# A change to a kernel

A Trainium2 kernel in Tile for eight cores. Each change is traced through the code before it is run; then its result is given, and at the end why.

## The inputs

From the reference program:

~~~python
kernel_name = 'mk_recurrent_d1_jaxref_r8_108117'
~~~

The reference program's inputs, by name, type and shape, before any split over the cores:

~~~text
L0_attn_x: bfloat16 [8, 512, 128]
L0_attn_Wq: bfloat16 [128, 128]
L0_attn_bq: bfloat16 [128]
L0_attn_Wdown: bfloat16 [128, 32]
L0_attn_bdown: bfloat16 [32]
L0_attn_Wup: bfloat16 [32, 256]
L0_attn_bup: bfloat16 [256]
L0_attn_Wout: bfloat16 [128, 128]
L0_attn_bout: bfloat16 [128]
L0_ffn_ln1_weight: bfloat16 [128]
L0_ffn_ln1_bias: bfloat16 [128]
L0_ffn_ln2_weight: bfloat16 [128]
L0_ffn_ln2_bias: bfloat16 [128]
L0_ffn_qkv_weight: bfloat16 [192, 128]
L0_ffn_proj_weight: bfloat16 [128, 128]
L0_ffn_router_weight: bfloat16 [128, 8]
L0_ffn_moe_w1: bfloat16 [8, 128, 256]
L0_ffn_moe_w2: bfloat16 [8, 256, 128]
~~~

## The kernel

This version passes the check below.

~~~python
import numpy as np
import ml_dtypes
from concourse import bass, mybir
from concourse import libnrt
BF = mybir.dt.bfloat16
F32 = mybir.dt.float32
HF = mybir.dt.float16
ACT = mybir.ActivationFunctionType
ALU = mybir.AluOpType
AX = mybir.AxisListType
EPS = 1e-05
CAP = 1280.0
NEG = -1.0e30
def input_shard_spec():
    return {"L0_attn_x": (None, ("core_a", "core_b", "hbm"), None)}
def _constants():
    p = np.arange(128)
    ident = np.eye(128, dtype=np.float32)
    same = p[:, None] // 32 == p[None, :] // 32
    strict = (same & (p[:, None] < p[None, :])).astype(np.float32)
    incl = (same & (p[:, None] <= p[None, :])).astype(np.float32)
    ind = np.zeros((128, 2, 8), np.float32)
    for sh in range(2):
        for s4 in range(4):
            ind[s4 * 32 : (s4 + 1) * 32, sh, sh * 4 + s4] = 1.0
    lo = np.zeros((4, 4, 8), np.float32)
    hi = np.zeros((4, 8, 8), np.float32)
    for s in range(4):
        lo[s, s + 1 :, :] = NEG
        hi[s, s + 5 :, :] = NEG
    mask = np.broadcast_to(np.concatenate([lo.reshape(-1), hi.reshape(-1)]), (128, 384))
    packed = np.concatenate([ident, strict, incl, ind.reshape(128, 16), mask], axis=1)
    pre = np.zeros((8, 64, 2, 128), np.float32)
    for c in range(8):
        for c2 in range(8):
            for s2 in range(8):
                for s in range(8):
                    if s2 < s or (s2 == s and c2 < c):
                        pre[c, c2 * 8 + s2, s // 4, (s % 4) * 32 : (s % 4 + 1) * 32] = 1.0
    return packed.astype(ml_dtypes.bfloat16), pre.reshape(8, 64, 256).astype(ml_dtypes.bfloat16)
def _routes(arm):
    rank = arm.logical % 8
    base = arm.logical - rank
    phys = [libnrt.logical_to_physical_core_id(base + r) for r in range(8)]
    masks = {r: libnrt.get_dma_mask_from_physical(phys[r], phys[0]) for r in range(1, 8)}
    return rank, libnrt.PhysicalAddress.from_phys(phys[0]), masks
def kernel(tc, ins, outs):
    nc = tc.nc
    out = outs[0]
    I = {k.replace("L0_", ""): v for k, v in ins.items()}
    packed_np, pre_np = _constants()
    packed_d = nc.inline_tensor(packed_np, name="packed_consts")
    pre_d = nc.inline_tensor(pre_np, name="prefix_masks")
    groups = [list(range(8))]
    isq = float(1.0 / np.sqrt(8.0))
    with (
        tc.sbuf_pool(name="sb", bufs=1) as sb,
        tc.psum_pool(name="psh", bufs=1) as psh,
        tc.psum_pool(name="psa", bufs=3) as psa,
        tc.psum_pool(name="psb", bufs=3) as psb,
    ):
        written_order = tc.manual_schedule(
            engines={mybir.EngineType.PE, mybir.EngineType.Activation, mybir.EngineType.DVE})
        written_order.__enter__()
        def T(shape, dt, name):
            return sb.tile(shape, dt, name=name)
        def A(shape, dt=F32):
            return psa.tile(shape, dt, tag="a", name="a")
        def B(shape, dt=F32):
            return psb.tile(shape, dt, tag="b", name="b")
        x = T([128, 4, 128], BF, "x")
        nc.sync.dma_start(
            out=x[:].rearrange("p (sh c) h -> p sh (c h)", sh=2),
            in_=I["attn_x"][:, :, :].rearrange("(sh s) (bh bl) h -> (s bh) sh (bl h)", sh=2, bl=2))
        cst = T([128, 784], BF, "cst")
        nc.scalar.dma_start(out=cst[:], in_=packed_d[:, :])
        ident = cst[:, 0:128]
        strict = cst[:, 128:256]
        incl = cst[:, 256:384]
        ind = cst[:, 384:400].rearrange("p (i s) -> p i s", i=2)
        mask_lo = cst[:, 400:528]
        mask_hi = cst[:, 528:784]
        wqkv = T([96, 2, 128], BF, "wqkv")
        nc.sync.dma_start(out=wqkv[:], in_=I["ffn_qkv_weight"][:, :].rearrange("(a o) h -> o a h", a=2))
        lnv = T([128, 4], BF, "lnv")
        for k, n in enumerate(["ffn_ln1_weight", "ffn_ln1_bias"]):
            nc.gpsimd.dma_start(out=lnv[:, k : k + 1], in_=I[n][:].unsqueeze(1))
        wdown = T([128, 32], BF, "wdown")
        nc.sync.dma_start(out=wdown[:], in_=I["attn_Wdown"][:, :])
        bdown = T([128, 1], BF, "bdown")
        nc.vector.memset(bdown[:], 1.0)
        nc.gpsimd.dma_start(out=bdown[0:32, :], in_=I["attn_bdown"][:].unsqueeze(1))
        wup = T([128, 256], BF, "wup")
        nc.gpsimd.memset(wup[:], 0.0)
        nc.sync.dma_start(out=wup[0:32, :], in_=I["attn_Wup"][:, :])
        nc.sync.dma_start(out=wup[32:33, :], in_=I["attn_bup"][:].unsqueeze(0))
        wq = T([128, 128], BF, "wq")
        nc.sync.dma_start(out=wq[:], in_=I["attn_Wq"][:, :])
        brow = T([128, 512], BF, "brow")
        nc.gpsimd.memset(brow[:], 0.0)
        nc.sync.dma_start(out=brow[0:1, 0:128], in_=I["attn_bq"][:].unsqueeze(0))
        wproj = T([128, 128], BF, "wproj")
        nc.sync.dma_start(out=wproj[:], in_=I["ffn_proj_weight"][:, :])
        for k, n in enumerate(["ffn_ln2_weight", "ffn_ln2_bias"]):
            nc.gpsimd.dma_start(out=lnv[:, k + 2 : k + 3], in_=I[n][:].unsqueeze(1))
        wr = T([128, 8], BF, "wr")
        nc.gpsimd.dma_start(out=wr[:], in_=I["ffn_router_weight"][:, :])
        w1 = T([128, 8, 256], BF, "w1")
        nc.sync.dma_start(out=w1[:], in_=I["ffn_moe_w1"][:, :, :].rearrange("e h f -> h e f"))
        pre = T([64, 2, 128], BF, "pre")
        pid = nc.gpsimd.partition_id()
        nc.gpsimd.dma_start(
            out=pre[:], in_=pre_d[bass.ds(pid, 1), :, :].rearrange("a k (i t) -> (a k) i t", i=2))
        w2 = T([128, 8, 2, 128], BF, "w2")
        nc.sync.dma_start(out=w2[:], in_=I["ffn_moe_w2"][:, :, :].rearrange("e (f a) h -> f e a h", a=2))
        wout = T([128, 128], BF, "wout")
        nc.sync.dma_start(out=wout[:], in_=I["attn_Wout"][:, :])
        bout = T([128, 128], BF, "bout")
        nc.sync.dma_start(out=bout[:], in_=I["attn_bout"][:].unsqueeze(0).to_broadcast([128, 128]))
        V, S, P, G = nc.vector, nc.scalar, nc.tensor, nc.gpsimd
        S.preload_act_table_set("natural_log_exp_and_others")
        wdT = T([128, 128], BF, "wdT")
        V.memset(wdT[:], 0.0)
        fill = T([128, 512], BF, "fill")
        V.memset(fill[:], 0.0)
        ones = T([128, 128], BF, "ones")
        V.memset(ones[:], 0.0)
        V.memset(ones[0:1, :], 1.0)
        eps1 = T([128, 2], F32, "eps1")
        V.memset(eps1[:, 0:1], EPS * EPS)
        V.memset(eps1[:, 1:2], EPS)
        iota8 = T([128, 4, 2, 8], F32, "iota8")
        G.iota(iota8[:], pattern=[[0, 8], [1, 8]], base=0, channel_multiplier=0, allow_small_or_imprecise_dtypes=True)
        idh = T([128, 128], HF, "idh")
        def warm(n, cols=512):
            warm_ps = B([128, cols])
            for _ in range(n):
                P.matmul(warm_ps[:], fill[:, 0:128], fill[:, 0:cols], start=True, stop=True)
        def mm(o, lhsT, rhs, start, stop):
            return P.matmul(o, lhsT, rhs, start=start, stop=stop, skip_group_check=True)
        def stats(src, n, name):
            st = T([128, n, 6], F32, name + "_st")
            mv = T([128, n, 2], F32, name + "_mv")
            for i in range(n):
                V.bn_stats(st[:, i, :], src[:, i, :])
            for i in range(n):
                V.bn_aggr(mv[:, i, :], st[:, i, :])
            return mv
        warm(7)
        S.copy(idh[:], ident)
        mv = stats(x, 4, "ln1")
        lv = T([128, 2, 4], F32, "lv")
        rs = T([128, 2, 4], F32, "rs")
        S.activation(lv[:, 0, :], mv[:, :, 1], ACT.Ln, bias=eps1[:, 0:1], scale=1.0 + EPS)
        S.activation(rs[:, 0, :], lv[:, 0, :], ACT.Exp, scale=-0.5)
        S.activation(lv[:, 1, :], mv[:, :, 1], ACT.Ln, bias=eps1[:, 1:2])
        S.activation(rs[:, 1, :], lv[:, 1, :], ACT.Exp, scale=-0.5)
        wt = T([128, 2, 192], BF, "wt")
        wtp = [A([128, 96], BF) for hh in range(2)]
        tv = [wtp[hh][:].rearrange("p (g c) -> p g c", g=2) for hh in range(2)]
        for hh in range(2):
            P.transpose(wtp[hh][:], wqkv[:, hh, :], ident[0:96, 0:96])
            S.copy(wt[:, hh, 0:64].rearrange("p (g c) -> p g c", g=2), tv[hh][:, :, 0:32])
            S.copy(wt[:, hh, 64:128].rearrange("p (g q d) -> p g q d", g=2, q=4),
                   tv[hh][:, :, 32:40].unsqueeze(2).to_broadcast([128, 2, 4, 8]))
        tpd = B([32, 128], BF)
        P.transpose(tpd[:], wdown[:], ident)
        S.copy(wdT[0:32, :], tpd[:])
        warm(1)
        wpn = T([128, 2, 128], BF, "wpn")
        for j in range(2):
            G.tensor_copy(wpn[:, :, j * 64 : (j + 1) * 64].rearrange("p a (d c) -> p a d c", d=8),
                          wproj[:].rearrange("p (a c d) -> p a d c", a=2, c=8))
        wp = T([128, 2, 2, 128], BF, "wp")
        G.memset(wp[:], 0.0)
        lnf = T([128, 4], F32, "lnf")
        xn = T([128, 4, 128], HF, "xn")
        xm = T([128, 4, 128], HF, "xm")
        lnT = T([128, 512], HF, "lnT")
        qk2 = T([128, 8, 128], HF, "qk2")
        v2 = T([128, 8, 8, 8], HF, "v2")
        def qk_heads(sh):
            pq = A([128, 4, 128])
            for s in range(4):
                for hh in range(2):
                    mm(pq[hh * 64 : (hh + 1) * 64, s, :], lnT[:, (sh * 4 + s) * 64 : (sh * 4 + s + 1) * 64],
                       wt[:, hh, 0:128], True, True)
            S.copy(qk2[:, sh * 4 : sh * 4 + 4, :], pq[:])
        wkv = T([128, 256], BF, "wkv")
        xnT = T([128, 512], BF, "xnT")
        for sh in range(2):
            tp = (A, B)[sh]([128, 256], HF)
            for bl in range(2):
                i = 2 * sh + bl
                V.tensor_scalar(xm[:, i, :], x[:, i, :], mv[:, i, 0:1], rs[:, 0, i : i + 1],
                                op0=ALU.subtract, op1=ALU.mult)
                P.transpose(tp[:].rearrange("h (s bl bh) -> h bl s bh", s=4, bl=2)[:, bl], xm[:, i, :], idh[:])
            if sh == 0:
                V.tensor_copy(lnf[:, 0:2], lnv[:, 0:2])
            S.activation(lnT[:, sh * 256 : (sh + 1) * 256], tp[:], ACT.Identity, bias=lnf[:, 1:2], scale=lnf[:, 0:1])
        for i in range(4):
            V.tensor_scalar(xn[:, i, :], x[:, i, :], mv[:, i, 0:1], rs[:, 1, i : i + 1],
                            op0=ALU.subtract, op1=ALU.mult)
        G.tensor_copy(lnf[:, 2:4], lnv[:, 2:4])
        pw = B([128, 2, 256])
        mm(pw[:, 0], wdT[:], wup[:], True, True)
        mm(pw[:, 1], bdown[:].to_broadcast([128, 128]), wup[:], True, True)
        def kv_weights(lo):
            for c, p, dst in ((0, 128, wkv[:, 0:256]), (1, 1, brow[0:1, 256:512])):
                pwv = pw[0:p, c].rearrange("p (g c) -> p g c", c=16)
                if lo:
                    S.copy(dst[:, 0:128].rearrange("p (g d) -> p g d", d=8), pwv[:, :, 0:8])
                else:
                    S.copy(dst[:, 128:256].rearrange("p (d g) -> p d g", d=8),
                           pwv[:, :, 8:16].rearrange("p g d -> p d g"))
        kv_weights(True)
        qk_heads(0)
        for hh in range(2):
            V.tensor_copy(wt[:, hh, 128:192].rearrange("p (d g q) -> p d g q", d=8, g=2),
                          tv[hh][:, :, 40:48].rearrange("p g d -> p d g").unsqueeze(3).to_broadcast([128, 8, 2, 4]))
        tp = B([128, 512], HF)
        for i in range(4):
            P.transpose(tp[:, i * 128 : (i + 1) * 128], xn[:, i, :], idh[:])
        V.tensor_copy(xnT[:], tp[:])
        qk_heads(1)
        def v_heads():
            pq = A([128, 8, 64])
            for s in range(8):
                for hh in range(2):
                    mm(pq[hh * 64 : (hh + 1) * 64, s, :], lnT[:, s * 64 : (s + 1) * 64], wt[:, hh, 128:192], True, True)
            S.copy(v2[:].rearrange("p t d h -> p t (d h)"), pq[:])
        st = {}
        def products(sh):
            nt, mask = ((4, mask_lo), (8, mask_hi))[sh]
            pr = T([128, 4, nt, 64], HF, f"pr2_{sh}")
            V.tensor_tensor(
                pr[:], qk2[:, sh * 4 : sh * 4 + 4, 0:64].unsqueeze(2).to_broadcast([128, 4, nt, 64]),
                qk2[:, 0:nt, 64:128].unsqueeze(1).to_broadcast([128, 4, nt, 64]), op=ALU.mult)
            st[sh] = (nt, mask, pr)
        def pair_scores(sh):
            nt, mask, pr = st[sh]
            sc = A([128, 4, nt, 8])
            scf = sc[:].rearrange("p s t h -> p (s t h)")
            mm(scf, ident, mask, True, False)
            for d in range(8):
                mm(scf, idh[:], pr[:].rearrange("p s t (h d) -> p (s t h) d", d=8)[:, :, d], False, d == 7)
            st[sh] = (nt, sc)
        def softmax(sh):
            nt, sc = st[sh]
            nm = T([128, 4, 8], BF, f"nm2_{sh}")
            V.tensor_reduce(nm[:], sc[:].rearrange("p s t h -> p s h t"), axis=AX.X, op=ALU.max, negate=True)
            mm(sc[:], ident, nm[:].unsqueeze(2).to_broadcast([128, 4, nt, 8]), False, True)
            e2 = T([128, 4, nt, 8], HF, f"e2_{sh}")
            S.activation(e2[:].rearrange("p s t h -> p (s t h)"), sc[:].rearrange("p s t h -> p (s t h)"),
                         ACT.Exp, scale=isq)
            st[sh] = (nt, e2)
        def denominator(sh):
            nt, e2 = st[sh]
            ao = A([128, 5, 64])
            zp = ao[:, 4, 0:32].rearrange("p (s h) -> p s h", h=8)
            for t in range(nt):
                mm(zp, idh[:], e2[:, :, t, :], t == 0, t == nt - 1)
            rz = T([128, 4, 8], F32, f"rz2_{sh}")
            S.activation(rz[:], zp, ACT.Ln)
            S.activation(rz[:], rz[:], ACT.Exp, scale=-1.0)
            st[sh] = (nt, e2, ao, rz)
        def values(sh, t0, t1):
            nt, e2, ao, rz = st[sh]
            for t in range(t0, t1):
                s0 = max(t - 4 * sh, 0)
                pv = T([128, 4 - s0, 8, 8], HF, f"pv{sh}_{t}")
                V.tensor_tensor(
                    pv[:], e2[:, s0:4, t, :].unsqueeze(2).to_broadcast([128, 4 - s0, 8, 8]),
                    v2[:, t].unsqueeze(1).to_broadcast([128, 4 - s0, 8, 8]), op=ALU.mult)
                mm(ao[:, s0:4, :], idh[:], pv[:].rearrange("p s d h -> p s (d h)"), t == 0, t == nt - 1)
        h1 = [psh.tile([128, 2, 128], F32, name=f"h1_{k}") for k in range(2)]
        xl = T([128, 4, 128], HF, "xl")
        l2T = T([128, 512], HF, "l2T")
        def project(sh):
            nt, e2, ao, rz = st[sh]
            aos = T([128, 4, 64], HF, f"aos{sh}")
            V.tensor_tensor(
                aos[:].rearrange("p s (d h) -> p s d h", d=8), ao[:, 0:4, :].rearrange("p s (d h) -> p s d h", d=8),
                rz[:].unsqueeze(2).to_broadcast([128, 4, 8, 8]), op=ALU.mult)
            aoT = T([128, 2, 128], HF, f"aoT{sh}")
            tp = A([128, 2, 128], HF)
            for m in range(2):
                P.transpose(tp[:, m, :], aos[:, 2 * m : 2 * m + 2, :].rearrange("p s c -> p (s c)"), idh[:])
            S.copy(aoT[:], tp[:])
            st[sh] = aoT
        def project_out(sh):
            aoT = st[sh]
            for s4 in range(4):
                for bl in range(2):
                    for hh in range(2):
                        c0 = hh * 64 + bl * 32
                        mm(h1[sh][s4 * 32 : (s4 + 1) * 32, bl, :], aoT[:, s4 // 2, c0 : c0 + 32],
                           wp[:, hh, s4 % 2, :], False, hh == 1)
        def ln2_stats(sh):
            mv2 = stats(h1[sh], 2, f"ln2{sh}")
            rb = T([128, 2], F32, f"rb{sh}")
            S.activation(rb[:], mv2[:, :, 1], ACT.Ln, bias=eps1[:, 1:2])
            S.activation(rb[:], rb[:], ACT.Exp, scale=-0.5)
            st[sh] = (mv2, rb)
        nmr = T([128, 2], F32, "nmr")
        def ln2_apply(sh):
            mv2, rb = st[sh]
            if sh == 0:
                V.scalar_tensor_tensor(nmr[:], mv2[:, :, 0], -1.0, rb[:], op0=ALU.mult, op1=ALU.mult)
            for i in range(2):
                if sh == 0:
                    S.activation(xl[:, i, :], h1[0][:, i, :], ACT.Identity, bias=nmr[:, i : i + 1], scale=rb[:, i : i + 1])
                else:
                    V.tensor_scalar(xl[:, 2 + i, :], h1[1][:, i, :], mv2[:, i, 0:1], rb[:, i : i + 1],
                                    op0=ALU.subtract, op1=ALU.mult)
        def ln2_transpose(sh):
            tp = A([128, 256], HF)
            for i in range(2):
                P.transpose(tp[:, i * 128 : (i + 1) * 128], xl[:, 2 * sh + i, :], idh[:])
            S.activation(l2T[:, sh * 256 : (sh + 1) * 256], tp[:], ACT.Identity, bias=lnf[:, 3:4], scale=lnf[:, 2:3])
        def logits(sh):
            lg = A([128, 2, 8])
            for i in range(2):
                mm(lg[:, i, :], l2T[:, (2 * sh + i) * 128 : (2 * sh + i + 1) * 128], wr[:], True, True)
            st[sh] = lg
        mx = T([128, 4, 8], F32, "mx")
        mi = T([128, 4, 8], mybir.dt.uint32, "mi")
        pick = T([128, 4, 2, 8], F32, "pick")
        sel = T([128, 2, 2, 8], BF, "sel")
        self_ = sel[:].rearrange("p a b e -> p (a b) e")
        def route(sh):
            lg = st[sh]
            for i in range(2):
                V.max(mx[:, 2 * sh + i, :], lg[:, i, :])
            for i in range(2):
                V.max_index(mi[:, 2 * sh + i, :], mx[:, 2 * sh + i, :], lg[:, i, :])
        def select():
            V.tensor_tensor(pick[:], iota8[:], mi[:, :, 0:2].unsqueeze(3).to_broadcast([128, 4, 2, 8]), op=ALU.is_equal)
            V.tensor_tensor(self_, pick[:, :, 0], pick[:, :, 1], op=ALU.add)
        q1 = T([128, 4, 128], BF, "q1")
        k1 = T([128, 4, 128], BF, "k1")
        v1 = T([128, 4, 128], BF, "v1")
        e1 = T([128, 4, 16, 9, 16], BF, "e1")
        rz1 = T([128, 4, 16], F32, "rz1")
        nm1 = T([128, 4, 16], BF, "nm1")
        pr1 = [T([128, 2048], BF, f"pr1_{i}") for i in range(4)]
        every = [pr1[k][:].rearrange("p (r f) -> p r f", r=8) for k in range(2)]
        av = T([128, 4, 128], BF, "av")
        def heads(dst, w, c, evac=True):
            pq = B([128, 4, 128])
            mm(pq[:], ones[:], brow[:, c : c + 128].unsqueeze(1).to_broadcast([128, 4, 128]), True, False)
            for i in range(4):
                mm(pq[:, i, :], xnT[:, i * 128 : (i + 1) * 128], w, False, i == 3)
            if evac:
                S.copy(dst[:], pq[:])
            return pq
        def qk(eng, i, h0, h1_):
            n = h1_ - h0
            eng.tensor_tensor(
                pr1[i][:, h0 * 128 : h1_ * 128].rearrange("p (h g d) -> p h g d", h=n, g=16),
                q1[:, i, h0 * 8 : h1_ * 8].rearrange("p (h d) -> p h d", d=8).unsqueeze(2).to_broadcast([128, n, 16, 8]),
                k1[:, i, :].rearrange("p (g d) -> p g d", d=8).unsqueeze(1).to_broadcast([128, n, 16, 8]),
                op=ALU.mult)
        sc1 = {}
        def fold_products(i):
            v = pr1[i][:].rearrange("p (c d) -> p c d", d=8)
            G.tensor_tensor(v[:, :, 0:4], v[:, :, 0:4], v[:, :, 4:8], op=ALU.add)
        def scores(i, d0, d1):
            first = i // 2 not in sc1
            if first:
                sc1[i // 2] = B([128, 2, 256])
            for d in range(d0, d1):
                mm(sc1[i // 2][:, i % 2, :], ident, pr1[i][:].rearrange("p (c d) -> p c d", d=8)[:, :, d],
                   first and d == 0, False)
        def soft1(k):
            sc = sc1[k]
            t = slice(2 * k, 2 * k + 2)
            V.tensor_reduce(nm1[:, t, :], sc[:].rearrange("p i (h g) -> p i h g", g=16), axis=AX.X, op=ALU.max, negate=True)
            mm(sc[:], ident, nm1[:, t, :].rearrange("p i h -> p (i h)").unsqueeze(2).to_broadcast([128, 32, 16]),
               False, True)
            return S.activation(e1[:, t, :, 8, :].rearrange("p i h g -> p (i h) g"),
                                sc[:].rearrange("p i (h g) -> p (i h) g", g=16), ACT.Exp, scale=isq)
        def weigh(eng, i, h0=0, h1_=16):
            n = h1_ - h0
            eng.tensor_tensor(
                e1[:, i, h0:h1_, 0:8, :], e1[:, i, h0:h1_, 8:9, :].to_broadcast([128, n, 8, 16]),
                v1[:, i, :].rearrange("p (d g) -> p d g", d=8).unsqueeze(1).to_broadcast([128, n, 8, 16]),
                op=ALU.mult)
        oc1 = {}
        e1p = T([128, 4, 144, 8], BF, "e1p")
        def fold(eng, i):
            v = e1[:, i].rearrange("p h d g -> p (h d) g")
            eng.tensor_tensor(e1p[:, i], v[:, :, 0:8], v[:, :, 8:16], op=ALU.add)
        quarter = set()
        def fold2(eng, i):
            eng.tensor_tensor(e1p[:, i, :, 0:4], e1p[:, i, :, 0:4], e1p[:, i, :, 4:8], op=ALU.add)
            quarter.add(i)
        def gather1(i):
            k = i // 2
            first = k not in oc1
            if first:
                oc1[k] = B([128, 2, 144])
            n = 4 if i in quarter else 8
            for g in range(n):
                mm(oc1[k][:, i % 2, :], ident, e1p[:, i, :, g], first and g == 0, not first and g == n - 1)
        def divide1(k):
            t = slice(2 * k, 2 * k + 2)
            rz = rz1[:, t, :].rearrange("p i h -> p (i h)")
            o = oc1[k][:].rearrange("p i (h d) -> p (i h) d", d=9)
            V.reciprocal(rz, o[:, :, 8])
            V.tensor_tensor(av[:, t, :].rearrange("p i (h d) -> p (i h) d", d=8), o[:, :, 0:8],
                            rz.unsqueeze(2).to_broadcast([128, 32, 8]), op=ALU.mult)
        avT = T([128, 512], BF, "avT")
        so = T([128, 4, 128], BF, "so")
        def output_transpose():
            tp = B([128, 512], BF)
            for i in range(4):
                P.transpose(tp[:, i * 128 : (i + 1) * 128], av[:, i, :], ident)
            V.tensor_copy(avT[:], tp[:])
        def output1():
            pso = B([128, 4, 128])
            for i in range(4):
                mm(pso[:, i, :], avT[:, i * 128 : (i + 1) * 128], wout[:], True, True)
            V.tensor_tensor(so[:], pso[:], bout[:].unsqueeze(1).to_broadcast([128, 4, 128]), op=ALU.add)
        gl = T([128, 2, 8, 2, 256], BF, "gl")
        w1v = w1[:].rearrange("p e (f a) -> p e a f", a=2)
        ov = out[:, :, :].rearrange("(sh s) (r bh bl) h -> sh s bh r (bl h)", sh=2, r=8, bl=2)
        w_ = T([128, 4, 8], F32, "w_")
        def fc1(k, e):
            f1 = A([128, 2, 256])
            for a in range(2):
                mm(f1[:, a, :], w1v[:, e, a, :], l2T[:, k * 256 : (k + 1) * 256], True, True)
            return S.activation(gl[:, k, e], f1[:], ACT.Gelu_apprx_tanh)
        f2s, fws = {}, {}
        def fc2(k, i, eg, e0=0, e1=4, banks=1):
            if e0 == 0:
                f2s[k, i, eg] = [(A if k else B)([128, 4 // banks, 128]) for _ in range(banks)]
            n = 4 // len(f2s[k, i, eg])
            for e in range(e0, e1):
                for a in range(2):
                    mm(f2s[k, i, eg][e // n][:, e % n, :], gl[:, k, eg * 4 + e, a, i * 128 : (i + 1) * 128],
                       w2[:, eg * 4 + e, a, :], a == 0, a == 1)
        def scale(k, i, eg, nv=4):
            f2 = f2s[k, i, eg]
            n = 4 // len(f2)
            fw = T([128, 4, 128], BF, f"fw{k}{eg}{i}")
            fws[k, i, eg] = fw
            w4 = w_[:, 2 * k + i, eg * 4 : eg * 4 + 4]
            if nv:
                V.tensor_tensor(fw[:, 0:nv], f2[0][:, 0:nv], w4[:, 0:nv].unsqueeze(2).to_broadcast([128, nv, 128]), op=ALU.mult)
            for e in range(nv, 4):
                S.activation(fw[:, e, :], f2[e // n][:, e % n, :], ACT.Copy, scale=w4[:, e : e + 1])
        def pair(eng, k, i, eg):
            fw = fws[k, i, eg]
            eng.tensor_tensor(fw[:, 0:2], fw[:, 0:2], fw[:, 2:4], op=ALU.add)
        def acc(k, i, eg, n=2):
            for e in range(n):
                mm(h1[k][:, i, :], ident, fws[k, i, eg][:, e, :], False, eg == 1 and e == n - 1)
        gate = T([128, 4, 128], BF, "gate")
        def silu(k, i0, i1):
            t = slice(2 * k + i0, 2 * k + i1)
            S.activation(gate[:, t, :], h1[k][:, i0:i1, :], ACT.Silu)
        def gated(k, i0, i1):
            t = slice(2 * k + i0, 2 * k + i1)
            V.tensor_tensor(gate[:, t, :], gate[:, t, :], so[:, t, :], op=ALU.mult)
        def residual(k, i0, i1):
            t = slice(2 * k + i0, 2 * k + i1)
            V.tensor_tensor(every[k][:, 0, i0 * 128 : i1 * 128], gate[:, t, :].rearrange("p i h -> p (i h)"),
                            x[:, t, :].rearrange("p i h -> p (i h)"), op=ALU.add)
        def store(k):
            for s in range(4):
                eng = nc.scalar if k and s % 2 else nc.sync
                eng.dma_start(out=ov[k, s], in_=every[k][s * 32 : (s + 1) * 32])
        heads(q1, wq[:], 0)
        heads(k1, wkv[:, 0:128], 256)
        v_heads()
        products(0)
        pair_scores(0)
        products(1)
        qk(G, 1, 8, 16)
        qk(G, 3, 0, 16)
        fold_products(3)
        kv_weights(False)
        for hh in range(2):
            tp = B([128, 128], BF)
            P.transpose(tp[:], wpn[:, hh, :], ident)
            S.copy(wp[0:64, hh, 0, :], tp[0:64, :])
            S.copy(wp[64:128, hh, 1, :], tp[64:128, :])
        pair_scores(1)
        softmax(0)
        v1_ps = heads(v1, wkv[:, 128:256], 384, False)
        qk(V, 0, 0, 16)
        denominator(0)
        softmax(1)
        for k in range(2):
            mm(h1[k][:], idh[:], xn[:, 2 * k : 2 * k + 2, :], True, False)
        scores(0, 0, 2)
        values(0, 0, 4)
        denominator(1)
        S.copy(v1[:], v1_ps[:])
        qk(V, 1, 0, 8)
        scores(0, 2, 4)
        values(1, 0, 2)
        scores(0, 4, 5)
        values(1, 2, 4)
        project(0)
        scores(0, 5, 6)
        values(1, 4, 6)
        scores(0, 6, 7)
        values(1, 6, 8)
        project_out(0)
        qk(V, 2, 0, 8)
        scores(0, 7, 8)
        scores(1, 0, 2)
        project(1)
        ln2_stats(0)
        scores(1, 2, 5)
        qk(V, 2, 8, 16)
        project_out(1)
        scores(1, 5, 8)
        ln2_apply(0)
        ln2_stats(1)
        scores(2, 0, 4)
        ln2_transpose(0)
        scores(2, 4, 6)
        soft1(0)
        scores(2, 6, 8)
        scores(3, 0, 4)
        logits(0)
        ln2_apply(1)
        ln2_transpose(1)
        weigh(G, 1, 8, 16)
        weigh(V, 0, 0, 2)
        last_exp = soft1(1)
        route(0)
        logits(1)
        warm(6, 256)
        route(1)
        select()
        pc = A([8, 8])
        for i in range(4):
            last_pc = mm(pc[:], ind[:, i // 2, :], sel[:, i // 2, i % 2, :], i == 0, i == 3)
        weigh(V, 0, 2, 6)
        cnt = T([8, 8], BF, "cnt")
        counted = V.tensor_copy(cnt[:], pc[:])
        S.preload_act_table_set("gelu_apprx_tanh_and_others")
        call = T([64, 8], BF, "call")
        exchange = tc.collective(replica_groups=groups, shared_outs=[call[:], pr1[0][:], pr1[1][:]], sems=3)
        cc = exchange.__enter__()
        inc = cc.remote_dma_broadcast_einops(call[:], cnt[:], remote_sem=cc.sems[0], repeat="R s e -> S (R s) e")
        sent = nc.cur_bb.bb.instructions[-1]
        cc.wait_inc(cc.sems[0], inc, acquire=[call[:]])
        after_sent = tc.issue_after(sent)
        after_sent.__enter__()
        dl = T([128, 4, 1], F32, "dl")
        th = T([128, 4, 1], F32, "th")
        w0 = T([128, 4, 8], F32, "w0")
        G.tensor_tensor(dl[:], mx[:, :, 0:1], mx[:, :, 1:2], op=ALU.subtract)
        G.tensor_tensor(w0[:], pick[:, :, 0], pick[:, :, 1], op=ALU.subtract)
        weigh(G, 2, 8, 16)
        rk = B([128, 2, 2, 8])
        mm(rk[:], strict, sel[:], True, False)
        mm(rk[:, :, 0, :], strict, sel[:, :, 1, :], False, False)
        mm(rk[:, :, 1, :], incl, sel[:, :, 0, :], False, False)
        weigh(V, 0, 6, 16)
        fold(V, 0)
        weigh(V, 1, 0, 8)
        fold(V, 1)
        fold2(G, 1)
        weigh(V, 2, 0, 8)
        fold(G, 2)
        fc1(0, 0)
        S.activation(th[:], dl[:], ACT.Tanh, scale=0.5)
        for e in range(1, 5):
            fc1(0, e)
        gather1(0)
        fc1(0, 5)
        fc2(0, 0, 0, 0, 1)
        V.scalar_tensor_tensor(w0[:], w0[:], 0.5, th[:].to_broadcast([128, 4, 8]), op0=ALU.mult, op1=ALU.mult)
        weigh(V, 3, 0, 4)
        V.scalar_tensor_tensor(w0[:], self_, 0.5, w0[:], op0=ALU.mult, op1=ALU.add)
        weigh(V, 3, 4, 16)
        fc1(0, 6)
        fc2(0, 0, 0, 1, 4)
        fc1(0, 7)
        for sh in range(2):
            mm(rk[:, sh], pre[:, sh, :], call[:].unsqueeze(1).to_broadcast([64, 2, 8]), False, sh == 1)
        V.scalar_tensor_tensor(w_[:], rk[:].rearrange("p a b e -> p (a b) e"), CAP, w0[:], op0=ALU.is_lt, op1=ALU.mult)
        fc1(1, 0)
        fc1(1, 1)
        gather1(1)
        divide1(0)
        fold(V, 3)
        scale(0, 0, 0)
        pair(G, 0, 0, 0)
        fold2(V, 2)
        fc1(1, 2)
        fc2(0, 1, 0, 0, 2)
        fc1(1, 3)
        fc2(0, 1, 0, 2, 4)
        fc1(1, 4)
        scale(0, 1, 0)
        pair(G, 0, 1, 0)
        fc1(1, 5)
        fc1(1, 6)
        gather1(3)
        fc1(1, 7)
        S.preload_act_table_set("silu_and_others")
        gather1(2)
        fc2(0, 0, 1)
        divide1(1)
        scale(0, 0, 1)
        pair(G, 0, 0, 1)
        fc2(0, 1, 1)
        scale(0, 1, 1, 0)
        pair(G, 0, 1, 1)
        output_transpose()
        fc2(1, 1, 0)
        scale(1, 1, 0)
        pair(G, 1, 1, 0)
        fc2(1, 0, 0)
        scale(1, 0, 0, 0)
        output1()
        acc(0, 0, 0)
        acc(0, 1, 0)
        acc(0, 0, 1)
        fc2(1, 0, 1)
        acc(0, 1, 1)
        fc2(1, 1, 1, banks=2)
        scale(1, 0, 1)
        silu(0, 0, 2)
        gated(0, 0, 2)
        acc(1, 1, 0)
        acc(1, 0, 0, 4)
        scale(1, 1, 1, 2)
        residual(0, 0, 2)
        acc(1, 0, 1, 4)
        acc(1, 1, 1, 4)
        silu(1, 0, 1)
        silu(1, 1, 2)
        gated(1, 0, 1)
        gated(1, 1, 2)
        residual(1, 0, 2)
        after_sent.__exit__(None, None, None)
        written_order.__exit__(None, None, None)
        for arm in tc.SwitchCoreId([mybir.EngineType.Pool], n=128):
            rank, dst, masks = _routes(arm)
            for k in range(2):
                if rank:
                    cc.remote_dma(
                        every[k][:, rank, :], every[k][:, 0, :], remote_sem=cc.sems[1 + k],
                        pid=dst.pnc, routing_id=dst.rid, dma_engine_mask=masks[rank])
                else:
                    cc.wait_inc(cc.sems[1 + k], sum(bin(m).count("1") for m in masks.values()), acquire=[pr1[k][:]])
        for k in range(2):
            store(k)
        exchange.__exit__(None, None, None)
~~~

## The check

Each version is built for the chip and then run in the instruction-level simulator with its race detector on. The run must end, and the outputs must be finite and agree with the reference within bounds. A version can fail by a data race, a semaphore race, a deadlock, NaN or inf, wrong values, a read of memory that it has not written, or a refusal by the build. The simulator fills memory that was never written with NaN and refuses most reads of bytes that still belong to an earlier tile. Tile gives a tile its slot at its first write; tiles of one tag take their slots in the order in which the code first writes them, while other ready work may be reordered; a deadlock over slots is found when the kernel is built.

## Change 1, to the kernel above

~~~diff
--- before.py
+++ after.py
@@ -101,16 +101,8 @@
         nc.sync.dma_start(out=brow[0:1, 0:128], in_=I["attn_bq"][:].unsqueeze(0))
         wproj = T([128, 128], BF, "wproj")
         nc.sync.dma_start(out=wproj[:], in_=I["ffn_proj_weight"][:, :])
-        for k, n in enumerate(["ffn_ln2_weight", "ffn_ln2_bias"]):
-            nc.gpsimd.dma_start(out=lnv[:, k + 2 : k + 3], in_=I[n][:].unsqueeze(1))
-        wr = T([128, 8], BF, "wr")
-        nc.gpsimd.dma_start(out=wr[:], in_=I["ffn_router_weight"][:, :])
         w1 = T([128, 8, 256], BF, "w1")
         nc.sync.dma_start(out=w1[:], in_=I["ffn_moe_w1"][:, :, :].rearrange("e h f -> h e f"))
-        pre = T([64, 2, 128], BF, "pre")
-        pid = nc.gpsimd.partition_id()
-        nc.gpsimd.dma_start(
-            out=pre[:], in_=pre_d[bass.ds(pid, 1), :, :].rearrange("a k (i t) -> (a k) i t", i=2))
         w2 = T([128, 8, 2, 128], BF, "w2")
         nc.sync.dma_start(out=w2[:], in_=I["ffn_moe_w2"][:, :, :].rearrange("e (f a) h -> f e a h", a=2))
         wout = T([128, 128], BF, "wout")
@@ -129,8 +121,6 @@
         eps1 = T([128, 2], F32, "eps1")
         V.memset(eps1[:, 0:1], EPS * EPS)
         V.memset(eps1[:, 1:2], EPS)
-        iota8 = T([128, 4, 2, 8], F32, "iota8")
-        G.iota(iota8[:], pattern=[[0, 8], [1, 8]], base=0, channel_multiplier=0, allow_small_or_imprecise_dtypes=True)
         idh = T([128, 128], HF, "idh")
         def warm(n, cols=512):
             warm_ps = B([128, cols])
@@ -146,39 +136,75 @@
             for i in range(n):
                 V.bn_aggr(mv[:, i, :], st[:, i, :])
             return mv
-        warm(7)
-        S.copy(idh[:], ident)
-        mv = stats(x, 4, "ln1")
+        lnf = T([128, 4], F32, "lnf")
+        xn = T([128, 4, 128], HF, "xn")
+        xm = T([128, 4, 128], HF, "xm")
+        lnT = T([128, 512], HF, "lnT")
+        qk2 = T([128, 8, 128], HF, "qk2")
+        v2 = T([128, 8, 8, 8], HF, "v2")
+        xnT = T([128, 512], BF, "xnT")
         lv = T([128, 2, 4], F32, "lv")
         rs = T([128, 2, 4], F32, "rs")
-        S.activation(lv[:, 0, :], mv[:, :, 1], ACT.Ln, bias=eps1[:, 0:1], scale=1.0 + EPS)
-        S.activation(rs[:, 0, :], lv[:, 0, :], ACT.Exp, scale=-0.5)
-        S.activation(lv[:, 1, :], mv[:, :, 1], ACT.Ln, bias=eps1[:, 1:2])
+        mvs = [stats(x[:, 2 * sh : 2 * sh + 2, :], 2, f"ln1{sh}") for sh in range(2)]
+        warm(7)
+        V.tensor_copy(lnf[:, 0:2], lnv[:, 0:2])
+        def root(v, sh, exp):
+            t = slice(2 * sh, 2 * sh + 2)
+            if exp:
+                S.activation(rs[:, v, t], lv[:, v, t], ACT.Exp, scale=-0.5)
+            elif v:
+                S.activation(lv[:, 1, t], mvs[sh][:, :, 1], ACT.Ln, bias=eps1[:, 1:2])
+            else:
+                S.activation(lv[:, 0, t], mvs[sh][:, :, 1], ACT.Ln, bias=eps1[:, 0:1], scale=1.0 + EPS)
+        root(0, 0, False)
+        S.copy(idh[:], ident)
+        root(0, 0, True)
+        root(0, 1, False)
+        root(1, 0, False)
+        root(0, 1, True)
+        root(1, 1, False)
         S.activation(rs[:, 1, :], lv[:, 1, :], ACT.Exp, scale=-0.5)
+        def normalise(eng, dst, v, i):
+            eng.tensor_scalar(dst[:, i, :], x[:, i, :], mvs[i // 2][:, i % 2, 0:1], rs[:, v, i : i + 1],
+                              op0=ALU.subtract, op1=ALU.mult)
+        for i in range(4):
+            normalise(G, xn, 1, i)
         wt = T([128, 2, 192], BF, "wt")
         wtp = [A([128, 96], BF) for hh in range(2)]
         tv = [wtp[hh][:].rearrange("p (g c) -> p g c", g=2) for hh in range(2)]
         for hh in range(2):
             P.transpose(wtp[hh][:], wqkv[:, hh, :], ident[0:96, 0:96])
-            S.copy(wt[:, hh, 0:64].rearrange("p (g c) -> p g c", g=2), tv[hh][:, :, 0:32])
-            S.copy(wt[:, hh, 64:128].rearrange("p (g q d) -> p g q d", g=2, q=4),
-                   tv[hh][:, :, 32:40].unsqueeze(2).to_broadcast([128, 2, 4, 8]))
         tpd = B([32, 128], BF)
         P.transpose(tpd[:], wdown[:], ident)
+        lnT_ps = [A([128, 256], HF), B([128, 256], HF)]
+        for i in range(4):
+            normalise(V, xm, 0, i)
+            P.transpose(lnT_ps[i // 2][:].rearrange("h (s bl bh) -> h bl s bh", s=4, bl=2)[:, i % 2], xm[:, i, :], idh[:])
+        for hh in range(2):
+            S.copy(wt[:, hh, 0:64].rearrange("p (g c) -> p g c", g=2), tv[hh][:, :, 0:32])
+        S.activation(lnT[:, 0:256], lnT_ps[0][:], ACT.Identity, bias=lnf[:, 1:2], scale=lnf[:, 0:1])
+        for hh in range(2):
+            V.tensor_copy(wt[:, hh, 64:128].rearrange("p (g q d) -> p g q d", g=2, q=4),
+                          tv[hh][:, :, 32:40].unsqueeze(2).to_broadcast([128, 2, 4, 8]))
+        V.tensor_scalar(lnT[:, 256:512], lnT_ps[1][:], lnf[:, 0:1], lnf[:, 1:2], op0=ALU.mult, op1=ALU.add)
         S.copy(wdT[0:32, :], tpd[:])
-        warm(1)
         wpn = T([128, 2, 128], BF, "wpn")
         for j in range(2):
             G.tensor_copy(wpn[:, :, j * 64 : (j + 1) * 64].rearrange("p a (d c) -> p a d c", d=8),
                           wproj[:].rearrange("p (a c d) -> p a d c", a=2, c=8))
         wp = T([128, 2, 2, 128], BF, "wp")
         G.memset(wp[:], 0.0)
-        lnf = T([128, 4], F32, "lnf")
-        xn = T([128, 4, 128], HF, "xn")
-        xm = T([128, 4, 128], HF, "xm")
-        lnT = T([128, 512], HF, "lnT")
-        qk2 = T([128, 8, 128], HF, "qk2")
-        v2 = T([128, 8, 8, 8], HF, "v2")
+        for k, n in enumerate(["ffn_ln2_weight", "ffn_ln2_bias"]):
+            nc.gpsimd.dma_start(out=lnv[:, k + 2 : k + 3], in_=I[n][:].unsqueeze(1))
+        wr = T([128, 8], BF, "wr")
+        nc.gpsimd.dma_start(out=wr[:], in_=I["ffn_router_weight"][:, :])
+        pre = T([64, 2, 128], BF, "pre")
+        pid = nc.gpsimd.partition_id()
+        nc.gpsimd.dma_start(
+            out=pre[:], in_=pre_d[bass.ds(pid, 1), :, :].rearrange("a k (i t) -> (a k) i t", i=2))
+        G.tensor_copy(lnf[:, 2:4], lnv[:, 2:4])
+        iota8 = T([128, 4, 2, 8], F32, "iota8")
+        G.iota(iota8[:], pattern=[[0, 8], [1, 8]], base=0, channel_multiplier=0, allow_small_or_imprecise_dtypes=True)
         def qk_heads(sh):
             pq = A([128, 4, 128])
             for s in range(4):
@@ -187,24 +213,6 @@
                        wt[:, hh, 0:128], True, True)
             S.copy(qk2[:, sh * 4 : sh * 4 + 4, :], pq[:])
         wkv = T([128, 256], BF, "wkv")
-        xnT = T([128, 512], BF, "xnT")
-        for sh in range(2):
-            tp = (A, B)[sh]([128, 256], HF)
-            for bl in range(2):
-                i = 2 * sh + bl
-                V.tensor_scalar(xm[:, i, :], x[:, i, :], mv[:, i, 0:1], rs[:, 0, i : i + 1],
-                                op0=ALU.subtract, op1=ALU.mult)
-                P.transpose(tp[:].rearrange("h (s bl bh) -> h bl s bh", s=4, bl=2)[:, bl], xm[:, i, :], idh[:])
-            if sh == 0:
-                V.tensor_copy(lnf[:, 0:2], lnv[:, 0:2])
-            S.activation(lnT[:, sh * 256 : (sh + 1) * 256], tp[:], ACT.Identity, bias=lnf[:, 1:2], scale=lnf[:, 0:1])
-        for i in range(4):
-            V.tensor_scalar(xn[:, i, :], x[:, i, :], mv[:, i, 0:1], rs[:, 1, i : i + 1],
-                            op0=ALU.subtract, op1=ALU.mult)
-        G.tensor_copy(lnf[:, 2:4], lnv[:, 2:4])
-        pw = B([128, 2, 256])
-        mm(pw[:, 0], wdT[:], wup[:], True, True)
-        mm(pw[:, 1], bdown[:].to_broadcast([128, 128]), wup[:], True, True)
         def kv_weights(lo):
             for c, p, dst in ((0, 128, wkv[:, 0:256]), (1, 1, brow[0:1, 256:512])):
                 pwv = pw[0:p, c].rearrange("p (g c) -> p g c", c=16)
@@ -213,16 +221,19 @@
                 else:
                     S.copy(dst[:, 128:256].rearrange("p (d g) -> p d g", d=8),
                            pwv[:, :, 8:16].rearrange("p g d -> p d g"))
-        kv_weights(True)
         qk_heads(0)
+        pw = B([128, 2, 256])
+        mm(pw[:, 0], wdT[:], wup[:], True, True)
+        mm(pw[:, 1], bdown[:].to_broadcast([128, 128]), wup[:], True, True)
         for hh in range(2):
             V.tensor_copy(wt[:, hh, 128:192].rearrange("p (d g q) -> p d g q", d=8, g=2),
                           tv[hh][:, :, 40:48].rearrange("p g d -> p d g").unsqueeze(3).to_broadcast([128, 8, 2, 4]))
+        qk_heads(1)
+        kv_weights(True)
         tp = B([128, 512], HF)
         for i in range(4):
             P.transpose(tp[:, i * 128 : (i + 1) * 128], xn[:, i, :], idh[:])
         V.tensor_copy(xnT[:], tp[:])
-        qk_heads(1)
         def v_heads():
             pq = A([128, 8, 64])
             for s in range(8):
@@ -471,12 +482,12 @@
             for s in range(4):
                 eng = nc.scalar if k and s % 2 else nc.sync
                 eng.dma_start(out=ov[k, s], in_=every[k][s * 32 : (s + 1) * 32])
+        products(0)
         heads(q1, wq[:], 0)
         heads(k1, wkv[:, 0:128], 256)
-        v_heads()
-        products(0)
         pair_scores(0)
         products(1)
+        v_heads()
         qk(G, 1, 8, 16)
         qk(G, 3, 0, 16)
         fold_products(3)
~~~

### Trace

1. Hunks in order.
 - Hunk 1 moves the Pool-queue loads of `lnv[:, 2:4]`, `wr` and `pre` (with `pid`) later.
 - Hunk 2 moves `iota8` later.
 - Hunk 3 splits `stats(x, 4, "ln1")` into two halves, `mvs`. It issues Ln/Exp through `root`, puts the `xn` normalisation on Pool, and regroups the `wt` copies, the `lnT_ps` tiles (one A, one B) and `wdT`. It drops `warm(1)` (tag b), and the `wt` 64:128 copies and half of `lnT` go to DVE.
 - Hunk 4 drops the old LN1 loop and the early `pw`.
 - Hunk 5 orders the work as `qk_heads(0)`, `pw`, the `wt` 128:192 copies, `qk_heads(1)`, `kv_weights(True)`, then the `xnT` transposes.
 - Hunk 6 puts `products(0)` before `heads`, and `v_heads` after `products(1)`.

2. Are moved names defined and written before their first read? `lnf`, `xn`, `xm`, `lnT`, `xnT` and `lv` are created ahead of `mvs`. `V.tensor_copy(lnf[:, 0:2], lnv[:, 0:2])` reads columns loaded by the first `lnv` loop, which stays in place. `G.tensor_copy(lnf[:, 2:4], lnv[:, 2:4])` now comes directly after the moved loads of columns 2 and 3, and Tile records that dependency. `wr` is first read in `logits`, `pre` in the second `rk` product and `iota8` in `select`, all far later. `pw` is read by `kv_weights`, whose calls follow both `mm(pw...)` lines. No name is read early.

3. Does `root` fill every element? With `t` = 0:2 or 2:4, the calls write lv0[0:2], rs0[0:2], lv0[2:4], lv1[0:2], rs0[2:4], lv1[2:4], and then `rs[:, 1, :]` is taken from all of lv1. Each Exp follows its Ln. The biases are unchanged: `eps1[:, 0:1]` with scale 1+EPS for v=0, and `eps1[:, 1:2]` for v=1. The `mvs[sh][:, :, 1]` shape is [128,2], matching `lv[:, v, t]`. For i=0, 1, 3, `normalise` uses mean `mvs[0][:,0]`, `mvs[0][:,1]` and `mvs[1][:,1]`, each paired with column i of `rs`. The indexing is exact.

4. Is each new operand legal?
 - `normalise(G, xn, 1, i)` has x, mean, rs and xn all in SBUF, so Pool's ban on PSUM is not touched. Its two scalars are both F32.
 - `V.tensor_scalar(lnT[:, 256:512], lnT_ps[1][:], lnf[:, 0:1], lnf[:, 1:2], ...)` has one PSUM tensor and two F32 pointer scalars. The Trainium skill's PSUM page limits VectorE to one PSUM tensor input, excludes pointer scalars from that count, and permits reads of any dtype at element alignment; the output is in SBUF.
 - The `wt` 64:128 copy reads [128,2,8] broadcast to [128,2,4,8], three free dimensions, like the 128:192 copy already on DVE.
 These operands close as legal.

5. Is the arithmetic kept? The activation gave scale*in+bias with lnf[0] as scale and lnf[1] as bias. The DVE form multiplies by `lnf[:, 0:1]` and adds `lnf[:, 1:2]`. The ScalarE affine is a single fused rounding, so only a small fp32 rounding difference precedes the fp16 store. A near-tie in the router could in principle notice this, but only through an effect far below the bf16 noise in the weights.

6. Do the tag "a" slots (3) close? The first writes run wtp0, wtp1, lnT_ps[0], then pq of `qk_heads(0)`. Both wtp tiles live until the `wt` 128:192 copies. pq(0) can take the slot of lnT_ps[0], whose last reader is the `lnT[:, 0:256]` activation. That activation is on ScalarE ahead of the pq copy and from PE needs only transposes 0 and 1, both earlier there. Were slot 0 demanded instead, the 128:192 DVE copies would need only wtp and would write columns that `qk_heads(0)` does not read, so they need no later PE work. pq(1) follows those copies. Next come sc0, the `v_heads` pq, sc1 and ao0. At sc1, sc0 is live and the v pq is freed by the `v2` copy, which precedes every sc1 consumer on ScalarE; `softmax(0)` then frees sc0. No cycle appears.

7. Do the tag "b" slots (3) close? The order is warm, tpd, lnT_ps[1], pw, tp(xn), q1, k1, then two wp transposes and v1. pw takes the warm slot. tp(xn) needs tpd's slot, freed by `S.copy(wdT[0:32, :], tpd[:])`, or lnT_ps[1]'s, freed on DVE; both releases depend on earlier PE transposes. q1 and k1 use the two slots beside pw, which lives until `kv_weights(False)`. The wp transposes wait on the q1 and k1 copies, which ScalarE reaches earlier. The removed `warm(1)` carried no data.

8. Can the written orders of PE, ACT and DVE form a cross-engine cycle?
 - PE: wtp, tpd, xm transposes, qk(0), pw, qk(1), xn transposes, q1.
 - ACT: roots with idh, wt 0:64, lnT low, wdT, qk2 low, qk2 high, wkv low, then the q1 copy.
 - DVE: stats, lnf, xm, wt 64:128, lnT high, wt 128:192, xnT, products(0).
 PE's qk(0) needs lnT low and wt 0:128; each precedes any item waiting for qk(0). pw needs wdT, ahead of the qk2 low copy on ACT. qk(1) needs lnT high, ahead of products(0). The xn transposes need Pool's four `normalise` ops, which need rs1 from ACT and nothing from PE. Moving products(0) before `heads` leaves it waiting only on the low qk2 copy. `products(1)` on DVE needs the high qk2 copy, also earlier, and `v_heads` needs wt 128:192. The graph runs forward.

9. Could DVE and ACT collide in a wtp bank, since `S.copy` reads 0:32 and DVE reads 32:40? The PSUM page warns that read against read also collides, but these are accesses to one tile, and Tile serialises same-bank pairs of two engines within a tensor. lnT_ps[0] and lnT_ps[1] occupy different banks, so PE writing one while ACT reads the other is clear.

10. Does splitting the stats break storage? Names become `ln10_st`, `ln11_mv` and so on, distinct from `ln20_st`. Growth is padding only. `G.iota`, the loads and the `lnf` copy stay on Pool ahead of the exchange, whose text and counts are untouched.

11. Forecast: the riskiest new access is PE's `qk_heads(0)` wanting an A slot while both wtp tiles live. The `S.activation(lnT[:, 0:256], lnT_ps[0][:], ...)` line closes it by freeing the third slot first. The remaining doubt is numeric, from the rounding change in step 5. A pass is expected.

Verdict before the run: it passes the check (chance of passing: 86 in 100).

### Result

The version passed the check.

## Why change 1 passed

A near version read memory that it had not written, or went out of bounds:

~~~text
concourse.bass_interp.WorkerFailure: Worker process crashed during simulation: 1 (exit code 1), 2 (exit code 1), 3 (exit code 1), 4 (exit code 1), 5 (exit code 1), 6 (exit code 1), 7 (exit code 1), 8 (exit code 1)
Worker 1 raised RuntimeError: Attempt to read data for sbuf tensor lnv_114 (id: 9) accessed memory that's uninitialized
(The other workers' errors are in this exception's `raised`, and on stderr.)
~~~

From that version to this one:

~~~diff
--- before.py
+++ after.py
@@ -170,5 +170,4 @@
         for i in range(4):
             normalise(G, xn, 1, i)
-        G.tensor_copy(lnf[:, 2:4], lnv[:, 2:4])
         wt = T([128, 2, 192], BF, "wt")
         wtp = [A([128, 96], BF) for hh in range(2)]
@@ -204,4 +203,5 @@
         nc.gpsimd.dma_start(
             out=pre[:], in_=pre_d[bass.ds(pid, 1), :, :].rearrange("a k (i t) -> (a k) i t", i=2))
+        G.tensor_copy(lnf[:, 2:4], lnv[:, 2:4])
         iota8 = T([128, 4, 2, 8], F32, "iota8")
         G.iota(iota8[:], pattern=[[0, 8], [1, 8]], base=0, channel_multiplier=0, allow_small_or_imprecise_dtypes=True)
~~~

The place that could most easily break is the load of `lnv[:, 2:4]`. The change moves the loop over `"ffn_ln2_weight"` and `"ffn_ln2_bias"` below `G.memset(wp[:], 0.0)`, so its only reader must stand below it too. That reader is `G.tensor_copy(lnf[:, 2:4], lnv[:, 2:4])`, which here stands after the `pre` load.

Tile takes dependencies from the order in which the code issues instructions. A read written after a DMA waits for that DMA; a read written before it gets no such wait and sees whatever the bytes hold. This rule comes from Tile's access tracking, and the message bears it out.

The near version had the copy right after the `normalise(G, xn, 1, i)` loop, above the two loads. Its run stopped with "accessed memory that's uninitialized" on `lnv_114`. The message names the tensor, not the instruction; the copy is the reader, since the only other read, `V.tensor_copy(lnf[:, 0:2], lnv[:, 0:2])`, follows its own loads, which did not move. The lines that differ only move that copy.

The other movers also stay in order: `wr`, `pre` and `iota8` are all written above `logits`, the `pre` product and `select`.

The trace in hindsight. The forecast was right. Step 2 decided it, by placing the `lnf[:, 2:4]` copy after the loads of those columns.

Two phrases in step 2 are false. "directly after the moved loads of columns 2 and 3": the `wr` load, `partition_id()` and the `pre` load stand between. "`pre` in the second `rk` product": three products on `rk` come first, so `pre` enters in the fourth and fifth. Neither changes the conclusion.

Step 11 named the A slot of `qk_heads(0)` as the riskiest access, while the near version failed at the read that step 2 closed in one sentence.

The pass settles the slot and order doubts of steps 6 to 8 for this build, and the rounding doubt of step 5 for these inputs. It settles nothing about the chip (not run).

To carry over. When a change moves loads later in the code, find every reader of those columns and check that it is still written after the load, because Tile orders a read only behind writes issued before it.
